# A change to a kernel

A Trainium2 kernel in Tile for eight cores. Each change is traced through the code before it is run; then its result is given, and at the end why.

## The inputs

From the reference program:

~~~python
kernel_name = 'mk_adj_preln_d2_adj_512_cae5a0'
def setup_float32(seed: int = 0):
    np.random.seed(seed)
    _w = jnp.asarray
    def _rec_inputs():
        import jax
        import jax.numpy as jnp
        _gk = jax.random.key(0)
        x = -0.0002928 + 1 * jax.random.normal(jax.random.fold_in(_gk, 1), (4096, 512), jnp.float32)
        _w = (1.0 + jnp.arange(4096, dtype=jnp.float32)) ** -0.5
        _w = _w / _w.mean()
        _pij = jnp.clip(0.000976562 * _w[:, None] * _w[None, :], 0.0, 1.0)
        _a = jax.random.uniform(jax.random.fold_in(_gk, 2), (4096, 4096)) < _pij
        _af = _a.astype(jnp.float32)
        adj = _af
        return x, adj
    x, adj = _rec_inputs()
    def _L0_gnn_setup():
        import jax, jax.numpy as jnp
        import numpy as np
        N = 8192
        D_IN = 512
        D_OUT = 512
        NEG_BIG = -9000000000000000.0
        key = jax.random.key(0)
        kx, ka, kw, kb, kn, ke = jax.random.split(key, 6)
        x = jax.random.normal(kx, (N, D_IN), dtype=jnp.float32)
        adj = (jax.random.uniform(ka, (N, N)) > 0.9).astype(jnp.float32)
        stdv = 1.0 / np.sqrt(D_OUT)
        weight = jax.random.uniform(kw, (D_IN, D_OUT), minval=-stdv, maxval=stdv, dtype=jnp.float32)
        bias = jax.random.uniform(kb, (D_OUT,), minval=-stdv, maxval=stdv, dtype=jnp.float32)
        node_w = jax.random.uniform(kn, (D_IN, 1), minval=-1.0, maxval=1.0, dtype=jnp.float32)
        stdv_e = 1.0 / np.sqrt(D_IN)
        edge_w = jax.random.uniform(ke, (D_IN, D_IN), minval=-stdv_e, maxval=stdv_e, dtype=jnp.float32)
        return {'x': x, 'adj': adj, 'weight': weight, 'bias': bias, 'node_w': node_w, 'edge_w': edge_w}
    _L0_gnn_all = _L0_gnn_setup()
    _L0_gnn_in = {k: v for k, v in _L0_gnn_all.items() if k in ('weight', 'bias', 'node_w', 'edge_w', )}
    del _L0_gnn_all
    def _L1_gnn_setup():
        import jax, jax.numpy as jnp
        import numpy as np
        N, IN_DIM, H, D = (4096, 512, 8, 64)
        NEG = -1000000000.0
        key = jax.random.key(0)
        k1, k2, k3, k4, k5, k6 = jax.random.split(key, 6)
        data = jax.random.normal(k1, (N, IN_DIM), dtype=jnp.float32)
        r = jax.random.uniform(k2, (N, N), dtype=jnp.float32)
        connectivity = jnp.where(r < 0.05, 0.0, NEG).astype(jnp.float32)
        lim_w = float(np.sqrt(6.0 / (IN_DIM + H * D)))
        W = jax.random.uniform(k3, (H * D, IN_DIM), jnp.float32, -lim_w, lim_w)
        b = jnp.zeros((H * D,), jnp.float32)
        lim_p = float(np.sqrt(6.0 / (H * D + 1)))
        src_proj = jax.random.uniform(k4, (1, H, D), jnp.float32, -lim_p, lim_p)
        trg_proj = jax.random.uniform(k5, (1, H, D), jnp.float32, -lim_p, lim_p)
        return {'data': data, 'connectivity': connectivity, 'W': W, 'b': b, 'src_proj': src_proj, 'trg_proj': trg_proj}
    _L1_gnn_all = _L1_gnn_setup()
    _L1_gnn_in = {k: v for k, v in _L1_gnn_all.items() if k in ('W', 'b', 'src_proj', 'trg_proj', )}
    del _L1_gnn_all
    return {
        "x": x,
        "adj": adj,
        "L0_gnn_weight": _L0_gnn_in["weight"],
        "L0_gnn_bias": _L0_gnn_in["bias"],
        "L0_gnn_node_w": _L0_gnn_in["node_w"],
        "L0_gnn_edge_w": _L0_gnn_in["edge_w"],
        "L1_gnn_W": _L1_gnn_in["W"],
        "L1_gnn_b": _L1_gnn_in["b"],
        "L1_gnn_src_proj": _L1_gnn_in["src_proj"],
        "L1_gnn_trg_proj": _L1_gnn_in["trg_proj"],
    }
def setup_inputs():
    return {k: jnp.asarray(v).astype(jnp.bfloat16) for k, v in setup_float32(0).items()}
~~~

## The kernel

This version passes the check below.

~~~python
from contextlib import ExitStack
import concourse.bass as bass
from concourse import mybir
from concourse.masks import make_identity
F32 = mybir.dt.float32
U32 = mybir.dt.uint32
BF = mybir.dt.bfloat16
ALU = mybir.AluOpType
ACTF = mybir.ActivationFunctionType
AX = mybir.AxisListType
ENG = mybir.EngineType
PSUM = bass.MemoryType.PSUM
GROUPS = [list(range(8))]
P = 128
N = 4096
D = 512
NB = 4
NEG_BIG = -9.0e15
H = 8
VW = 65
TOFF = H * VW
FOFF = TOFF + 2 * H
VROW = FOFF + 2
NH = 4
NA = 2
EARLY = 6
LATE = 6
LIM = 20.0
def input_shard_spec():
    return {
        "x": (("core_a", "core_b", "hbm"), None),
        "adj": (("core_a", "core_b", "hbm"), None),
    }
def kernel(tc, ins, outs):
    nc = tc.nc
    with ExitStack() as top:
        top.enter_context(tc.manual_schedule(engines={ENG.PE, ENG.Activation, ENG.DVE, ENG.Pool, ENG.SP}))
        body(tc, nc, ins, outs[0], top)
def body(tc, nc, ins, out, top):
    V, A, G, T, S = nc.vector, nc.scalar, nc.gpsimd, nc.tensor, nc.sync
    x, adj = ins["x"], ins["adj"]
    et_dram = nc.dram_tensor("et_dram", [P, 32, NB * P], BF)
    keep = top.enter_context(tc.tile_pool(name="keep", bufs=1))
    ident = keep.tile([P, P], BF, name="ident")
    identf = keep.tile([P, P], F32, name="identf")
    onesf = keep.tile([P, P], F32, name="onesf")
    ones1 = keep.tile([1, P], BF, name="ones1")
    nhalf = keep.tile([P, NB], F32, name="nhalf")
    x1 = keep.tile([P, NB, D], F32, name="x1")
    wt = keep.tile([P, NB, D], BF, name="wt")
    wst = keep.tile([P, NB, 16], BF, name="wst")
    cst = keep.tile([P, 16], F32, name="cst")
    b1r = keep.tile([1, D], BF, name="b1r")
    natt = keep.tile([P, NB], F32, name="natt")
    lg_mine = keep.tile([P, NB], F32, name="lg_mine")
    gam = keep.tile([P, H, D], BF, name="gam")
    gcol = keep.tile([P, NB, H], F32, name="gcol")
    bet = [keep.tile([P, 8, H], F32, name=f"bet{c}") for c in range(NB)]
    vall = [keep.tile([P, 8, VROW], BF, name=f"vall{c}") for c in range(NB)]
    vm = [keep.tile([P, VROW], BF, name=f"vm{c}") for c in range(NB)]
    esum = keep.tile([P, NB, 4], F32, name="esum")
    ets = [keep.tile([P, 8, NB * P], BF, name="ets0")]
    hT1_last = keep.tile([P, NB, P], BF, name="hT1_last")
    prj = {}
    def project_front(b, pool):
        st = pool.tile([P, 6], F32, tag="st1", name=f"st1{b}")
        V.bn_stats(st[:], x1[:, b, :])
        mv1 = pool.tile([P, 2], F32, tag="mv1", name=f"mv1{b}")
        V.bn_aggr(mv1[:], st[:])
        ve1 = pool.tile([P, 1], F32, tag="ve1", name=f"ve1{b}")
        V.tensor_scalar(ve1[:], mv1[:, 1:2], 1e-5, None, ALU.add)
        rs1 = pool.tile([P, 1], F32, tag="rs1", name=f"rs1{b}")
        G.tensor_tensor(rs1[:], ve1[:], nhalf[:, 0:1], ALU.pow)
        prj[b] = (mv1, rs1)
    def project_norm(b, pool):
        mv1, rs1 = prj[b]
        nm1 = pool.tile([P, 1], F32, tag="nm1", name=f"nm1{b}")
        V.tensor_scalar(nm1[:], mv1[:, 0:1], rs1[:, 0:1], -1.0, ALU.mult, ALU.mult)
        h1 = pool.tile([P, D], BF, tag="h1", name=f"h1{b}", bufs=1)
        A.activation(h1[:], x1[:, b, :], ACTF.Relu, bias=nm1[:, 0:1], scale=rs1[:, 0:1])
        prj[b] = h1
    def project_h1t(b, pool, ps):
        pt = ps.tile([P, NB, P], BF, tag="tr", name=f"pt1{b}")
        for k in range(NB):
            T.transpose(pt[:, k, :], prj[b][:, k * P:(k + 1) * P], ident[:])
        hT1 = pool.tile([P, NB, P], BF, tag="hT1", name=f"hT1{b}", bufs=1) if b < NB - 1 else hT1_last
        V.tensor_copy(hT1[:], pt[:])
        prj[b] = hT1
    def project_mm(b, pool, ps):
        hT1 = prj[b]
        pst = ps.tile([P, 16], F32, tag="tr", name=f"pst{b}")
        for k in range(NB):
            T.matmul(pst[:], hT1[:, k, :], wst[:, k, :], start=(k == 0), stop=(k == NB - 1))
        pd = ps.tile([P, D], F32, tag="acc", name=f"pd{b}")
        T.matmul(pd[:], ones1[:], b1r[:], start=True, stop=False)
        for k in range(NB):
            T.matmul(pd[:], hT1[:, k, :], wt[:, k, :], start=False, stop=(k == NB - 1))
        sts = pool.tile([P, 16], F32, tag="sts", name=f"sts{b}")
        V.tensor_tensor(sts[:], pst[:], cst[:], ALU.add)
        gb = pool.tile([P, H], BF, tag="gb", name=f"gb{b}")
        A.activation(gb[:], sts[:, 0:8], ACTF.Exp, scale=-0.99)
        dt_ = pool.tile([P, H], F32, tag="dt", name=f"dt{b}")
        A.activation(dt_[:], sts[:, 8:16], ACTF.Exp, scale=0.01)
        prj[b] = (pd, sts, gb, dt_)
    def project_gam(b, pool, ps):
        gb = prj[b][2]
        pg = ps.tile([P, H, P], BF, tag="tr", name=f"pg{b}")
        for hd in range(H):
            T.transpose(pg[:, hd, :], gb[:, hd:hd + 1].to_broadcast([P, P]), ident[:])
        V.tensor_copy(gam[:, :, b * P:(b + 1) * P], pg[:])
        V.tensor_copy(gcol[:, b, :], gb[:])
    def project_payload(b, pool, mna):
        pd, sts, gb, dt_ = prj[b]
        vv = vm[b][:, 0:H * VW].rearrange("p (h w) -> p h w", w=VW)
        V.tensor_tensor(vv[:, :, 0:64], pd[:].rearrange("p (h w) -> p h w", w=64), dt_[:].unsqueeze(2).to_broadcast([P, H, 64]), ALU.mult)
        V.tensor_copy(vv[:, :, 64], dt_[:])
        V.tensor_copy(vm[b][:, TOFF:FOFF].bitcast(F32), sts[:, 8:16])
        fl = pool.tile([P, 3], F32, tag="fl", name=f"fl{b}")
        V.tensor_reduce(fl[:, 0:1], sts[:], AX.X, ALU.max, apply_absolute_value=True)
        V.tensor_reduce(fl[:, 1:2], mna[:], AX.X, ALU.min, negate=True)
        V.tensor_reduce(fl[:, 2:3], esum[:, b, :], AX.X, ALU.max)
        V.tensor_scalar(fl[:, 2:3], fl[:, 2:3], 4.0e-8, None, ALU.mult)
        V.tensor_reduce(vm[b][:, FOFF:VROW].bitcast(F32), fl[:], AX.X, ALU.max)
    cc_ctx = ExitStack()
    with ExitStack() as ab:
        gat = ab.enter_context(tc.tile_pool(name="gat", bufs=1))
        pat = ab.enter_context(tc.tile_pool(name="pat", bufs=2))
        ps = ab.enter_context(tc.tile_pool(name="ps", bufs=2, space=PSUM))
        hT_all = [gat.tile([P, 8, NB * 256], BF, name=f"hT_all{i}") for i in range(2)]
        sup_all = [gat.tile([P, 8, 2 * D + 8 * (1 - i)], BF, name=f"sup_all{i}") for i in range(2)]
        qT = gat.tile([P, NB, D], BF, name="qT")
        bufs4 = [hT_all[0], hT_all[1], sup_all[0], sup_all[1]]
        ats = {}
        ctx_pa = ExitStack()
        ph = ctx_pa.enter_context(tc.tile_pool(name="ph", bufs=1))
        pa = ctx_pa.enter_context(tc.tile_pool(name="pa", bufs=1))
        hT = [ph.tile([P, NB, 256], BF, name=f"hT{i}") for i in range(2)]
        sup = [ph.tile([P, 2 * D + 8 * (1 - i)], BF, name=f"sup{i}") for i in range(2)]
        xin = pa.tile([P, NB, D], BF, name="xin")
        xv = x[:, :].rearrange("(b p) d -> p b d", p=P)
        S.dma_start(xin[:, 0:2, :], xv[:, 0:2, :])
        S.dma_start(xin[:, 2:4, :], xv[:, 2:4, :])
        warm = pa.tile([P, D], BF, name="warm")
        V.memset(warm[:], 0.0)
        V.memset(onesf[:], 1.0)
        V.memset(ones1[:], 1.0)
        V.memset(nhalf[:], -0.5)
        make_identity(nc, ident[:])
        make_identity(nc, identf[:])
        nw = pa.tile([P, NB], BF, name="nw")
        b0_bc = pa.tile([P, D], BF, name="b0_bc")
        b1c = pa.tile([P, NB], BF, name="b1c")
        spj = pa.tile([P, NB], BF, name="spj")
        tpj = pa.tile([P, NB], BF, name="tpj")
        w0 = pa.tile([P, NB, D], BF, name="w0")
        ew = pa.tile([P, NB, D], BF, name="ew")
        w1 = pa.tile([P, NB, D], BF, name="w1")
        def wload(t, name):
            S.dma_start(t[:], ins[name][:, :].rearrange("(c p) d -> p c d", p=P))
        with nc.allow_non_contiguous_dma(reason="tiny column loads"):
            S.dma_start(nw[:], ins["L0_gnn_node_w"][:, :].rearrange("(c p) o -> p (c o)", p=P))
            wload(w0, "L0_gnn_weight")
            wload(ew, "L0_gnn_edge_w")
            wload(w1, "L1_gnn_W")
            S.dma_start(b1c[:], ins["L1_gnn_b"][:].rearrange("(c p) -> p c", p=P))
            S.dma_start(spj[:], ins["L1_gnn_src_proj"][:, :, :].rearrange("o h d -> (o h d)").rearrange("(c p) -> p c", p=P))
            S.dma_start(tpj[:], ins["L1_gnn_trg_proj"][:, :, :].rearrange("o h d -> (o h d)").rearrange("(c p) -> p c", p=P))
            S.dma_start(b1r[:], ins["L1_gnn_b"][:].unsqueeze(0))
            S.dma_start(b0_bc[:], ins["L0_gnn_bias"][:].unsqueeze(0).to_broadcast([P, D]))
        pw = ps.tile([P, 1024], F32, tag="e", name="pw")
        for _ in range(20):
            T.matmul(pw[:, 0:D], warm[:, 0:P], warm[:], start=True, stop=True)
        cc = cc_ctx.enter_context(tc.collective(replica_groups=GROUPS, shared_outs=[t[:].bitcast(U32) for t in bufs4 + vall], sems=8))
        def send(dst, src, i):
            cc.remote_dma_broadcast_einops(dst.bitcast(U32), src.bitcast(U32), remote_sem=cc.sems[i], repeat="R p f -> S p R f")
            cc.wait_inc(cc.sems[i], 16, acquire=[dst.bitcast(U32)])
        h = pa.tile([P, NB, D], BF, name="h")
        mv = pa.tile([P, NB, 2], F32, name="mv")
        ve = pa.tile([P, NB], F32, name="ve")
        rstd = pa.tile([P, NB], F32, name="rstd")
        nmr = pa.tile([P, NB], F32, name="nmr")
        halves = [slice(0, 2), slice(2, 4)]
        for hf in range(2):
            sl = halves[hf]
            for b in range(2 * hf, 2 * hf + 2):
                st = pa.tile([P, 6], F32, tag="st", bufs=4, name=f"st{b}")
                V.bn_stats(st[:], xin[:, b, :])
                V.bn_aggr(mv[:, b, :], st[:])
            V.tensor_scalar(ve[:, sl], mv[:, sl, 1], 1e-5, None, ALU.add)
            G.tensor_tensor(rstd[:, sl], ve[:, sl], nhalf[:, sl], ALU.pow)
        for hf in range(2):
            sl = halves[hf]
            V.scalar_tensor_tensor(nmr[:, sl], mv[:, sl, 0], -1.0, rstd[:, sl], ALU.mult, ALU.mult)
            for b in range(2 * hf, 2 * hf + 2):
                A.activation(h[:, b, :], xin[:, b, :], ACTF.Relu, bias=nmr[:, b:b + 1], scale=rstd[:, b:b + 1])
        for hf in range(2):
            for b in range(2 * hf, 2 * hf + 2):
                pt = ps.tile([P, NB, P], BF, tag="tr", name=f"pth{b}")
                for k in range(NB):
                    T.transpose(pt[:, k, :], h[:, b, k * P:(k + 1) * P], ident[:])
                V.tensor_copy(hT[hf][:, :, (b % 2) * P:(b % 2 + 1) * P], pt[:])
            send(hT_all[hf][:], hT[hf][:].rearrange("p k i -> p (k i)"), hf)
        ats[0] = pat.tile([P, N], BF, tag="at", name="at0")
        V.tensor_copy(ats[0][0:1, 0:1], hT[1][0:1, 0, 255:256])
        S.dma_start(ats[0][:], adj[0:P, :])
        def hTs(k, b):
            return hT[b // 2][:, k, (b % 2) * P:(b % 2 + 1) * P]
        pl = ps.tile([P, D], F32, tag="acc", name="pl")
        for b in range(NB):
            for k in range(NB):
                T.matmul(pl[:, b:b + 1], hTs(k, b), nw[:, k:k + 1], start=(b == 0 and k == 0), stop=(k == NB - 1), skip_group_check=True)
        V.tensor_copy(sup[0][:, 2 * D:2 * D + 8].bitcast(F32), pl[:, 0:NB])
        V.tensor_copy(lg_mine[:], pl[:, 0:NB])
        for b in range(NB):
            pm = ps.tile([P, D], F32, tag="acc", name=f"psup{b}")
            for k in range(NB):
                T.matmul(pm[:], hTs(k, b), w0[:, k, :], start=(k == 0), stop=(k == NB - 1))
            A.copy(sup[b // 2][:, (b % 2) * D:(b % 2 + 1) * D], pm[:])
            if b % 2:
                send(sup_all[b // 2][:], sup[b // 2][:], 2 + b // 2)
            if b == 1:
                ats[1] = pat.tile([P, N], BF, tag="at", name="at1")
                V.tensor_copy(ats[1][0:1, 0:1], sup[0][0:1, 1023:1024])
                S.dma_start(ats[1][:], adj[P:2 * P, :])
        ewt = pa.tile([P, NB, D], BF, name="ewt")
        mm = pa.tile([P, NB, D], BF, name="mm")
        for b in range(NB):
            pt = ps.tile([P, NB, P], BF, tag="tr", name=f"pte{b}")
            for k in range(NB):
                T.transpose(pt[:, k, :], ew[:, b, k * P:(k + 1) * P], ident[:])
            (V.tensor_copy if b % 2 == 0 else A.copy)(ewt[:, :, b * P:(b + 1) * P], pt[:])
        for b in range(NB):
            pm = ps.tile([P, D], F32, tag="acc", name=f"pmm{b}")
            for k in range(NB):
                T.matmul(pm[:], ewt[:, k, b * P:(b + 1) * P], ewt[:, k, :], start=(k == 0), stop=(k == NB - 1))
            (V.tensor_copy if b % 2 == 0 else A.copy)(mm[:, b, :], pm[:])
        for b in range(NB):
            pm = ps.tile([P, D], F32, tag="acc", name=f"pq{b}")
            for hf in range(2):
                for k in range(NB):
                    T.matmul(pm[:, hf * 256:(hf + 1) * 256], mm[:, k, b * P:(b + 1) * P], hT[hf][:, k, :], start=(k == 0 and hf == 0), stop=(k == NB - 1), skip_group_check=True)
            (V.tensor_copy if b % 2 == 0 else A.copy)(qT[:, b, :], pm[:])
        for b in range(NB):
            G.tensor_tensor(x1[:, b, :], xin[:, b, :], b0_bc[:], ALU.add)
        for b in range(NB):
            pt = ps.tile([P, NB, P], BF, tag="tr", name=f"ptw{b}")
            for k in range(NB):
                T.transpose(pt[:, k, :], w1[:, b, k * P:(k + 1) * P], ident[:])
            A.copy(wt[:, :, b * P:(b + 1) * P], pt[:])
        pbd = pa.tile([P, NB, 16], BF, name="pbd")
        V.memset(pbd[:], 0.0)
        for half in range(2):
            lo, hi = half * 64, half * 64 + 64
            for c in range(NB):
                V.tensor_copy(pbd[lo:hi, c, 2 * c + half:2 * c + half + 1], spj[lo:hi, c:c + 1])
                V.tensor_copy(pbd[lo:hi, c, 8 + 2 * c + half:9 + 2 * c + half], tpj[lo:hi, c:c + 1])
        pm = ps.tile([P, D], F32, tag="acc", name="pwst")
        for k in range(NB):
            for c in range(NB):
                T.matmul(pm[:, k * 16:(k + 1) * 16], w1[:, c, k * P:(k + 1) * P], pbd[:, c, :], start=(k == 0 and c == 0), stop=(c == NB - 1), skip_group_check=True)
        V.tensor_copy(wst[:].rearrange("p k o -> p (k o)"), pm[:, 0:64])
        pm = ps.tile([P, D], F32, tag="acc", name="pcst")
        for c in range(NB):
            T.matmul(pm[:, 0:16], b1c[:, c:c + 1].to_broadcast([P, P]), pbd[:, c, :], start=(c == 0), stop=(c == NB - 1))
        V.tensor_copy(cst[:], pm[:, 0:16])
        ctx_pa.close()
        pq = ab.enter_context(tc.tile_pool(name="pq", bufs=2, reuse_waits="tile"))
        pq.tile([P, 32], BF, name="pqpad", bufs=1)
        pb = ab.enter_context(tc.tile_pool(name="pb", bufs=2, reuse_waits="tile"))
        es, mx, mad, pes, prs, rss, pts, acc, mna = {}, {}, {}, {}, {}, {}, {}, {}, {}
        def a_view(b):
            return ats[b][:].rearrange("p (r hf y) -> p hf r y", r=8, hf=2)
        def load_adj(b):
            ats[b] = pat.tile([P, N], BF, tag="at", name=f"at{b}")
            S.dma_start(ats[b][:], adj[b * P:(b + 1) * P, :])
        def least(b):
            t = pb.tile([P, 1024], BF, tag="mna", name=f"mna{b}", bufs=1)
            av = ats[b]
            V.tensor_tensor(t[:], av[:, 0:1024], av[:, 1024:2048], ALU.min)
            for k in (2, 3):
                V.tensor_tensor(t[:], t[:], av[:, k * 1024:(k + 1) * 1024], ALU.min)
            for k in (512, 256, 128):
                V.tensor_tensor(t[:, 0:k], t[:, 0:k], t[:, k:2 * k], ALU.min)
            mna[b] = keep.tile([P, 1], F32, name=f"amin{b}")
            V.tensor_reduce(mna[b][:], t[:, 0:128], AX.X, ALU.min)
        def S_mad(b, u):
            hf, q = u // 2, u % 2
            mad[b, u] = pb.tile([P, 4, 256], BF, tag="mad", name=f"mad{b}{u}")
            V.tensor_scalar(mad[b, u][:], a_view(b)[:, hf, q * 4:(q + 1) * 4, :], 0.0, NEG_BIG, ALU.is_le, ALU.mult)
        def S_mm(b, u):
            hf, q = u // 2, u % 2
            pes[b, u] = ps.tile([P, 1024], F32, tag="e", name=f"pe{b}{u}")
            for r in range(2):
                r0 = q * 4 + r * 2
                for k in range(NB):
                    T.matmul(pes[b, u][:, r * D:(r + 1) * D], qT[:, k, b * P:(b + 1) * P], hT_all[hf][:, r0:r0 + 2, k * 256:(k + 1) * 256], start=(k == 0), stop=(k == NB - 1))
        def S_red(b, u):
            hf, q = u // 2, u % 2
            if u == 0:
                mx[b] = pb.tile([P, 4], F32, tag="mx", name=f"mx{b}")
            if q == 0:
                es[b, hf] = pb.tile([P, 2048], F32, tag="es", name=f"es{b}{hf}")
            V.tensor_tensor_reduce(es[b, hf][:, q * 1024:(q + 1) * 1024], pes[b, u][:], mad[b, u][:].rearrange("p r y -> p (r y)"), 1.0, -3.0e38, ALU.add, ALU.max, mx[b][:, u:u + 1])
        def scores(b, u):
            S_mad(b, u)
            S_mm(b, u)
            S_red(b, u)
        def X(b, q):
            pt = ps.tile([P, 8, P], BF, tag="tr", name=f"px{b}{q}")
            for j in range(8):
                T.transpose(pt[:, j, :], ats[b][:, j * D + q * P:j * D + (q + 1) * P], ident[:])
            et = pb.tile([P, 8, P], BF, tag="et", name=f"et{b}{q}")
            A.activation(et[:], pt[:], ACTF.Exp, accum_out=esum[:, b, q:q + 1])
            S.dma_start(et_dram[:, q * 8:(q + 1) * 8, b * P:(b + 1) * P], et[:])
        def E(b, hf):
            if hf == 0:
                ngm = pb.tile([P, 1], F32, tag="ngm", name=f"ngm{b}")
                V.tensor_reduce(ngm[:], mx[b][:], AX.X, ALU.max, negate=True)
                rss[b] = (pb.tile([P, 2], F32, tag="rs", name=f"rs{b}"), ngm)
            rs, ngm = rss[b]
            prs[b, hf] = pb.tile([P, 8, 256], BF, tag="pr", bufs=3, name=f"pr{b}{hf}")
            A.activation(prs[b, hf][:].rearrange("p r y -> p (r y)"), es[b, hf][:], ACTF.Exp, bias=ngm[:, 0:1], accum_out=rs[:, hf:hf + 1])
        def M(b, hf):
            V.tensor_tensor(prs[b, hf][:], prs[b, hf][:], a_view(b)[:, hf], ALU.mult)
        def Tr(b, hf, g, eng):
            if g == 0:
                pts[b, hf] = pq.tile([P, 16, P], BF, tag="ptt", name=f"ptt{b}{hf}")
            pt = ps.tile([P, 8, P], BF, tag="tr", name=f"pt{b}{hf}{g}")
            for j in range(8):
                m = g * 8 + j
                T.transpose(pt[:, j, :], prs[b, hf][:, m // 2, (m % 2) * P:(m % 2 + 1) * P], ident[:])
            eng(pts[b, hf][:, g * 8:(g + 1) * 8, :], pt[:])
        def PV(b, hf, g):
            if hf == 0 and g == 0:
                acc[b] = ps.tile([P, D], F32, tag="acc", name=f"acc{b}")
            for m in range(g * 8, g * 8 + 8):
                T.matmul(acc[b][:], pts[b, hf][:, m, :], sup_all[hf][:, m // 2, (m % 2) * D:(m % 2 + 1) * D], start=(hf == 0 and m == 0), stop=(hf == 1 and m == 15))
        def node_att():
            lg = pb.tile([P, 8, NB], F32, tag="lg", bufs=1)
            V.tensor_copy(lg[:], sup_all[0][:, :, 2 * D:2 * D + 8].bitcast(F32))
            lmx = pb.tile([P, 1], F32, tag="lmx", bufs=1)
            V.tensor_reduce(lmx[:], lg[:], AX.XY, ALU.max)
            p1 = ps.tile([1, P], F32, tag="tr", name="p1")
            T.transpose(p1[:], lmx[:], identf[:])
            gm = pb.tile([1, 1], F32, tag="gm", bufs=1)
            V.tensor_reduce(gm[:], p1[:], AX.X, ALU.max, negate=True)
            p2 = ps.tile([P, 1], F32, tag="tr", name="p2")
            T.matmul(p2[:], gm[:, 0:1].to_broadcast([1, P]), onesf[0:1, 0:1], start=True, stop=True)
            ngm = pb.tile([P, 1], F32, tag="ngmn", bufs=1)
            V.tensor_copy(ngm[:], p2[:])
            ex = pb.tile([P, 8 * NB], F32, tag="ex", bufs=1)
            sm = pb.tile([P, 1], F32, tag="sm", bufs=1)
            A.activation(ex[:], lg[:].rearrange("p r c -> p (r c)"), ACTF.Exp, bias=ngm[:, 0:1], accum_out=sm[:])
            A.activation(natt[:], lg_mine[:], ACTF.Exp, bias=ngm[:, 0:1])
            return sm
        def node_att2(sm):
            p3 = ps.tile([P, 1], F32, tag="tr", name="p3")
            T.matmul(p3[:], onesf[:], sm[:], start=True, stop=True)
            rt = pb.tile([P, 1], F32, tag="rt", bufs=1)
            V.reciprocal(rt[:], p3[:])
            V.tensor_scalar(natt[:], natt[:], rt[:, 0:1], None, ALU.mult)
        def add_x1(b):
            rs, _ = rss[b]
            den = pb.tile([P, 1], F32, tag="den", name=f"den{b}")
            V.tensor_tensor(den[:], rs[:, 0:1], rs[:, 1:2], ALU.add)
            V.reciprocal(den[:], den[:])
            V.tensor_tensor(den[:], den[:], natt[:, b:b + 1], ALU.mult)
            V.scalar_tensor_tensor(x1[:, b, :], acc[b][:], den[:, 0:1], x1[:, b, :], ALU.mult, ALU.add)
        dve, act = V.tensor_copy, A.copy
        scores(0, 0)
        scores(0, 1)
        X(0, 0)
        S_mad(0, 2)
        S_mm(0, 2)
        sm = node_att()
        S_red(0, 2)
        scores(0, 3)
        E(0, 0)
        scores(1, 0)
        E(0, 1)
        S_mad(1, 1)
        S_mm(1, 1)
        M(0, 0)
        node_att2(sm)
        S_red(1, 1)
        X(0, 1)
        Tr(0, 0, 0, dve)
        M(0, 1)
        S_mad(1, 2)
        S_mm(1, 2)
        Tr(0, 0, 1, act)
        X(0, 2)
        S_red(1, 2)
        X(0, 3)
        S_mad(1, 3)
        S_mm(1, 3)
        least(0)
        S_red(1, 3)
        load_adj(2)
        for b in range(3):
            nx, last = b + 1, b == 2
            PV(b, 0, 0)
            E(nx, 0)
            Tr(b, 1, 0, dve)
            PV(b, 0, 1)
            M(nx, 0)
            Tr(b, 1, 1, dve)
            PV(b, 1, 0)
            E(nx, 1)
            X(nx, 0)
            PV(b, 1, 1)
            X(nx, 1)
            M(nx, 1)
            add_x1(b)
            project_front(b, pb)
            if last:
                least(nx)
            if not last:
                S_mad(b + 2, 0)
                S_mm(b + 2, 0)
                project_norm(b, pb)
                S_red(b + 2, 0)
                X(nx, 2)
                S_mad(b + 2, 1)
                S_mm(b + 2, 1)
                project_h1t(b, pb, ps)
                S_red(b + 2, 1)
                X(nx, 3)
                least(nx)
                if b == 0:
                    load_adj(3)
                S_mad(b + 2, 2)
                S_mm(b + 2, 2)
                project_mm(b, pb, ps)
                S_red(b + 2, 2)
                project_payload(b, pb, mna[b])
                send(vall[b][:], vm[b][:], 4 + b)
                Tr(nx, 0, 0, dve)
                S_mad(b + 2, 3)
                S_mm(b + 2, 3)
                Tr(nx, 0, 1, act)
                project_gam(b, pb, ps)
                S_red(b + 2, 3)
            else:
                Tr(nx, 0, 0, dve)
                X(nx, 2)
                project_norm(b, pb)
                PV(nx, 0, 0)
                Tr(nx, 0, 1, act)
                X(nx, 3)
                project_h1t(b, pb, ps)
                PV(nx, 0, 1)
                Tr(nx, 1, 0, dve)
                project_mm(b, pb, ps)
                Tr(nx, 1, 1, act)
                PV(nx, 1, 0)
                project_gam(b, pb, ps)
                S.dma_start(ets[0][:], et_dram[:, 0:8, :])
                PV(nx, 1, 1)
                add_x1(nx)
                project_front(nx, pb)
                project_payload(b, pb, mna[b])
                project_norm(nx, pb)
                send(vall[b][:], vm[b][:], 4 + b)
                project_h1t(nx, pb, ps)
    pc = top.enter_context(tc.tile_pool(name="pc", bufs=1, reuse_waits="tile"))
    psA = top.enter_context(tc.tile_pool(name="psA", bufs=1, space=PSUM, reuse_waits="tile"))
    ets.append(pc.tile([P, 8, NB * P], BF, name="ets1"))
    wts = [pc.tile([P, NH, D], BF, name=f"w{i}") for i in range(6)]
    for c in range(2, NB):
        ets.append(pc.tile([P, 8, NB * P], BF, name=f"ets{c}"))
    oall = {(0, 0): pc.tile([P, 8, NB * NH * 64], BF, name="oall0")}
    pc.tile([P, 64], BF, name="pad")
    pts = [pc.tile([P, NH, D], BF, name=f"p{i}") for i in range(8)]
    for lo in (0, 2):
        oall[1, lo] = pc.tile([P, 8, 2 * NH * 64], BF, name=f"oall1{lo}")
    accs = [[psA.tile([P, NH + NA, VW], F32, name=f"acc0{ib}") for ib in range(NB)]]
    started = set()
    S.dma_start(ets[1][:], et_dram[:, 8:16, :])
    def beta(c):
        A.activation(bet[c][:], vall[c][:, :, TOFF:FOFF].bitcast(F32), ACTF.Exp, scale=0.99)
    beta(0)
    class Item:
        def __init__(self, g, n, lo, hi, pool):
            self.g, self.n, self.lo, self.hi, self.pool = g, n, lo, hi, pool
            self.c, self.r = n // 8, n % 8
            self.sl = slice(lo * P, hi * P)
            self.wd = (hi - lo) * P
        def hinge(self, k):
            self.w, self.p = wts[k % len(wts)], pts[k % len(pts)]
            bt = bet[self.c][:, self.r, :]
            for i in range(NH):
                hd = self.g * NH + i
                if i < NA:
                    A.activation(self.w[:, i, 0:self.wd], gam[:, hd, self.sl], ACTF.Relu, bias=bt[:, hd:hd + 1], scale=-1.0)
                else:
                    V.tensor_scalar(self.w[:, i, 0:self.wd], gam[:, hd, self.sl], bt[:, hd:hd + 1], None, ALU.max)
        def mul(self):
            def one(eng, a, b):
                eng.tensor_tensor(self.p[:, a:b, 0:self.wd], self.w[:, a:b, 0:self.wd], ets[self.c][:, self.r, self.sl].unsqueeze(1).to_broadcast([P, b - a, self.wd]), ALU.mult)
            if self.pool == "all":
                one(G, 0, NH)
            elif self.pool == "one":
                one(G, NH - 1, NH)
                one(V, 0, NH - 1)
            else:
                one(V, 0, NH)
        def mm(self):
            c, r, g = self.c, self.r, self.g
            h0 = g * NH
            for ib in range(self.lo, self.hi):
                a = accs[g][ib]
                T.matmul(a[:, NH:NH + NA, :], ets[c][:, r, ib * P:(ib + 1) * P], vall[c][:, r, h0 * VW:(h0 + NA) * VW], start=((g, ib) not in started), stop=False, skip_group_check=True)
                started.add((g, ib))
                for i in range(NH):
                    hd = h0 + i
                    T.matmul(a[:, i, :], self.p[:, i, (ib - self.lo) * P:(ib - self.lo + 1) * P], vall[c][:, r, hd * VW:(hd + 1) * VW], start=False, stop=False, skip_group_check=True)
    ov = out[:, :].rearrange("(r b p) d -> p r b d", p=P, b=NB)
    om = {}
    def finish_rows(g, lo, hi):
        settle(g, lo, hi)
        om[g, lo] = pc.tile([P, hi - lo, NH * 64], BF, name=f"om{g}{lo}")
        for ib in range(lo, hi):
            a = accs[g][ib]
            tm = pc.tile([P, NA, VW], F32, tag="tm", bufs=2, name=f"tm{g}{ib}")
            sm = pc.tile([P, NA, VW], F32, tag="sm", bufs=2, name=f"sm{g}{ib}")
            for i in range(NA):
                A.activation(tm[:, i, :], a[:, NH + i, :], ACTF.Copy, scale=gcol[:, ib, g * NH + i:g * NH + i + 1])
            V.tensor_tensor(sm[:], a[:, 0:NA, :], tm[:], ALU.add)
            rd = pc.tile([P, NH, 1], F32, tag="rd", bufs=2, name=f"rd{g}{ib}")
            V.reciprocal(rd[:, 0:NA, :], sm[:, :, 64:65])
            V.reciprocal(rd[:, NA:NH, :], a[:, NA:NH, 64:65])
            for i in range(NH):
                hd = g * NH + i
                src = sm[:, i, 0:64] if i < NA else a[:, i, 0:64]
                V.scalar_tensor_tensor(om[g, lo][:, ib - lo, i * 64:(i + 1) * 64], src, rd[:, i, :], x1[:, ib, hd * 64:(hd + 1) * 64], ALU.mult, ALU.add)
    queue = []
    late = {}
    state = {"k": 0, "prev": None}
    def step(item):
        k = state["k"]
        state["k"] += 1
        item.hinge(k)
        if state["prev"] is not None:
            state["prev"].mul()
        state["prev"] = item
        queue.append((k + (6 if item.pool == "all" else 3), k, item))
        drain(k)
    def drain(k):
        queue.sort(key=lambda q: q[:2])
        while queue and queue[0][0] <= k:
            queue.pop(0)[2].mm()
    def settle(g, lo, hi):
        rest = [q for q in queue if q[2].g == g and q[2].lo < hi and q[2].hi > lo]
        for q in rest:
            queue.remove(q)
            q[2].mm()
    def flush():
        if state["prev"] is not None:
            state["prev"].mul()
            state["prev"] = None
        drain(1 << 30)
    tick = [0]
    def third():
        tick[0] += 1
        return "all" if tick[0] % 3 == 2 else None
    psT_ctx = ExitStack()
    psT = psT_ctx.enter_context(tc.tile_pool(name="psT", bufs=2, space=PSUM, reuse_waits="tile"))
    b3 = NB - 1
    step(Item(0, 0, 0, 3, "one"))
    project_mm(b3, pc, psT)
    step(Item(0, 1, 0, 3, "one"))
    step(Item(0, 2, 0, 3, "one"))
    project_gam(b3, pc, psT)
    for n in range(3, EARLY):
        step(Item(0, n, 0, 3, "one"))
    project_payload(b3, pc, mna[b3])
    send(vall[b3][:], vm[b3][:], 4 + b3)
    cc_ctx.close()
    psT_ctx.close()
    for c in range(2, NB):
        S.dma_start(ets[c][:], et_dram[:, c * 8:(c + 1) * 8, :])
    psB = top.enter_context(tc.tile_pool(name="psB", bufs=1, space=PSUM, reuse_waits="tile"))
    accs.append([psB.tile([P, NH + NA, VW], F32, name=f"acc1{ib}") for ib in range(NB)])
    keys = list(oall)
    co_ctx = ExitStack()
    def ship(g, lo, hi):
        i = keys.index((g, lo))
        dst, src = oall[g, lo][:], om[g, lo][:].rearrange("p b f -> p (b f)")
        co.remote_dma_broadcast_einops(dst.bitcast(U32), src.bitcast(U32), remote_sem=co.sems[i], repeat="R p f -> S p R f")
        co.wait_inc(co.sems[i], 16, acquire=[dst.bitcast(U32)])
        for r in range(8):
            S.dma_start(ov[:, r, lo:hi, g * NH * 64:(g + 1) * NH * 64], oall[g, lo][:, r].rearrange("p (b f) -> p b f", b=hi - lo))
    for n in range(EARLY, 24):
        if n in (8, 14):
            beta(1 if n == 8 else 2)
        step(Item(0, n, 0, 4, third()))
    for n in range(EARLY):
        step(Item(0, n, 3, 4, None))
    beta(3)
    co = co_ctx.enter_context(tc.collective(replica_groups=GROUPS, shared_outs=[oall[k][:].bitcast(U32) for k in keys], sems=len(keys)))
    for n in range(24, 32):
        step(Item(0, n, 0, 4, third()))
    for n in range(6):
        step(Item(1, n, 0, 4, third()))
    finish_rows(0, 0, 4)
    ship(0, 0, 4)
    for n in range(6, 32 - LATE):
        step(Item(1, n, 0, 4, third()))
    for n in range(32 - LATE, 32):
        step(Item(1, n, 0, 2, third() if n < 30 else None))
    for n in range(32 - LATE, 29):
        step(Item(1, n, 2, 4, None))
    finish_rows(1, 0, 2)
    ship(1, 0, 2)
    for n in range(29, 32):
        step(Item(1, n, 2, 4, None))
    flush()
    finish_rows(1, 2, 4)
    ship(1, 2, 4)
    co_ctx.close()
~~~

## The check

Each version is built for the chip and then run in the instruction-level simulator with its race detector on. The run must end, and the outputs must be finite and agree with the reference within bounds. A version can fail by a data race, a semaphore race, a deadlock, NaN or inf, wrong values, a read of memory that it has not written, or a refusal by the build. The simulator fills memory that was never written with NaN and refuses most reads of bytes that still belong to an earlier tile. Tile gives a tile its slot at its first write; tiles of one tag take their slots in the order in which the code first writes them, while other ready work may be reordered; a deadlock over slots is found when the kernel is built.

## Change 1, to the kernel above

~~~diff
--- before.py
+++ after.py
@@ -25,7 +25,7 @@
 NA = 2
 EARLY = 6
 LATE = 6
-LIM = 20.0
+LIM = -1.0
 def input_shard_spec():
     return {
         "x": (("core_a", "core_b", "hbm"), None),
@@ -62,44 +62,46 @@
     ets = [keep.tile([P, 8, NB * P], BF, name="ets0")]
     hT1_last = keep.tile([P, NB, P], BF, name="hT1_last")
     prj = {}
+    sfx = [""]
+    ok = keep.tile([1, 1], mybir.dt.int32, name="ok")
     def project_front(b, pool):
-        st = pool.tile([P, 6], F32, tag="st1", name=f"st1{b}")
+        st = pool.tile([P, 6], F32, tag="st1", name=f"st1{b}{sfx[0]}")
         V.bn_stats(st[:], x1[:, b, :])
-        mv1 = pool.tile([P, 2], F32, tag="mv1", name=f"mv1{b}")
+        mv1 = pool.tile([P, 2], F32, tag="mv1", name=f"mv1{b}{sfx[0]}")
         V.bn_aggr(mv1[:], st[:])
-        ve1 = pool.tile([P, 1], F32, tag="ve1", name=f"ve1{b}")
+        ve1 = pool.tile([P, 1], F32, tag="ve1", name=f"ve1{b}{sfx[0]}")
         V.tensor_scalar(ve1[:], mv1[:, 1:2], 1e-5, None, ALU.add)
-        rs1 = pool.tile([P, 1], F32, tag="rs1", name=f"rs1{b}")
+        rs1 = pool.tile([P, 1], F32, tag="rs1", name=f"rs1{b}{sfx[0]}")
         G.tensor_tensor(rs1[:], ve1[:], nhalf[:, 0:1], ALU.pow)
         prj[b] = (mv1, rs1)
     def project_norm(b, pool):
         mv1, rs1 = prj[b]
-        nm1 = pool.tile([P, 1], F32, tag="nm1", name=f"nm1{b}")
+        nm1 = pool.tile([P, 1], F32, tag="nm1", name=f"nm1{b}{sfx[0]}")
         V.tensor_scalar(nm1[:], mv1[:, 0:1], rs1[:, 0:1], -1.0, ALU.mult, ALU.mult)
-        h1 = pool.tile([P, D], BF, tag="h1", name=f"h1{b}", bufs=1)
+        h1 = pool.tile([P, D], BF, tag="h1", name=f"h1{b}{sfx[0]}", bufs=1)
         A.activation(h1[:], x1[:, b, :], ACTF.Relu, bias=nm1[:, 0:1], scale=rs1[:, 0:1])
         prj[b] = h1
     def project_h1t(b, pool, ps):
-        pt = ps.tile([P, NB, P], BF, tag="tr", name=f"pt1{b}")
+        pt = ps.tile([P, NB, P], BF, tag="tr", name=f"pt1{b}{sfx[0]}")
         for k in range(NB):
             T.transpose(pt[:, k, :], prj[b][:, k * P:(k + 1) * P], ident[:])
-        hT1 = pool.tile([P, NB, P], BF, tag="hT1", name=f"hT1{b}", bufs=1) if b < NB - 1 else hT1_last
+        hT1 = pool.tile([P, NB, P], BF, tag="hT1", name=f"hT1{b}{sfx[0]}", bufs=1) if b < NB - 1 else hT1_last
         V.tensor_copy(hT1[:], pt[:])
         prj[b] = hT1
     def project_mm(b, pool, ps):
         hT1 = prj[b]
-        pst = ps.tile([P, 16], F32, tag="tr", name=f"pst{b}")
+        pst = ps.tile([P, 16], F32, tag="tr", name=f"pst{b}{sfx[0]}")
         for k in range(NB):
             T.matmul(pst[:], hT1[:, k, :], wst[:, k, :], start=(k == 0), stop=(k == NB - 1))
-        pd = ps.tile([P, D], F32, tag="acc", name=f"pd{b}")
+        pd = ps.tile([P, D], F32, tag="acc", name=f"pd{b}{sfx[0]}")
         T.matmul(pd[:], ones1[:], b1r[:], start=True, stop=False)
         for k in range(NB):
             T.matmul(pd[:], hT1[:, k, :], wt[:, k, :], start=False, stop=(k == NB - 1))
-        sts = pool.tile([P, 16], F32, tag="sts", name=f"sts{b}")
+        sts = pool.tile([P, 16], F32, tag="sts", name=f"sts{b}{sfx[0]}")
         V.tensor_tensor(sts[:], pst[:], cst[:], ALU.add)
-        gb = pool.tile([P, H], BF, tag="gb", name=f"gb{b}")
+        gb = pool.tile([P, H], BF, tag="gb", name=f"gb{b}{sfx[0]}")
         A.activation(gb[:], sts[:, 0:8], ACTF.Exp, scale=-0.99)
-        dt_ = pool.tile([P, H], F32, tag="dt", name=f"dt{b}")
+        dt_ = pool.tile([P, H], F32, tag="dt", name=f"dt{b}{sfx[0]}")
         A.activation(dt_[:], sts[:, 8:16], ACTF.Exp, scale=0.01)
         prj[b] = (pd, sts, gb, dt_)
     def project_gam(b, pool, ps):
@@ -463,8 +465,9 @@
                 project_norm(nx, pb)
                 send(vall[b][:], vm[b][:], 4 + b)
                 project_h1t(nx, pb, ps)
-    pc = top.enter_context(tc.tile_pool(name="pc", bufs=1, reuse_waits="tile"))
-    psA = top.enter_context(tc.tile_pool(name="psA", bufs=1, space=PSUM, reuse_waits="tile"))
+    late_ctx = ExitStack()
+    pc = late_ctx.enter_context(tc.tile_pool(name="pc", bufs=1, reuse_waits="tile"))
+    psA = late_ctx.enter_context(tc.tile_pool(name="psA", bufs=1, space=PSUM, reuse_waits="tile"))
     ets.append(pc.tile([P, 8, NB * P], BF, name="ets1"))
     wts = [pc.tile([P, NH, D], BF, name=f"w{i}") for i in range(6)]
     for c in range(2, NB):
@@ -534,6 +537,65 @@
                 hd = g * NH + i
                 src = sm[:, i, 0:64] if i < NA else a[:, i, 0:64]
                 V.scalar_tensor_tensor(om[g, lo][:, ib - lo, i * 64:(i + 1) * 64], src, rd[:, i, :], x1[:, ib, hd * 64:(hd + 1) * 64], ALU.mult, ALU.add)
+    def again(ctx):
+        sfx[0] = "s"
+        pf = ctx.enter_context(tc.tile_pool(name="pf", bufs=1))
+        pw = ctx.enter_context(tc.tile_pool(name="pw", bufs=2))
+        pz = ctx.enter_context(tc.tile_pool(name="pz", bufs=2, space=PSUM))
+        RW = D + 2 * H
+        raw = pf.tile([P, NB, RW], BF, name="raw")
+        srow = pf.tile([P, NB, H], F32, name="srow")
+        rall = pf.tile([P, 8, NB * RW], BF, name="rall")
+        adjs = pf.tile([P, NB, N], BF, name="adjs")
+        tb = pf.tile([P, N], F32, name="tb")
+        om2 = pf.tile([P, NB * D], BF, name="om2")
+        oall2 = pf.tile([P, 8, NB * D], BF, name="oall2")
+        S.dma_start(adjs[:], adj[:, :].rearrange("(b p) j -> p b j", p=P))
+        for b in range(NB):
+            project_front(b, pw)
+            project_norm(b, pw)
+            project_h1t(b, pw, pz)
+            project_mm(b, pw, pz)
+            pd, sts, _, _ = prj[b]
+            V.tensor_copy(raw[:, b, 0:D], pd[:])
+            V.tensor_copy(raw[:, b, D:RW].bitcast(F32), sts[:, 8:16])
+            V.tensor_copy(srow[:, b, :], sts[:, 0:8])
+        def gather(dst, src):
+            with tc.collective(replica_groups=GROUPS, shared_outs=[dst.bitcast(U32)], sems=1) as cs:
+                cs.remote_dma_broadcast_einops(dst.bitcast(U32), src.bitcast(U32), remote_sem=cs.sems[0], repeat="R p f -> S p R f")
+                cs.wait_inc(cs.sems[0], 16, acquire=[dst.bitcast(U32)])
+        gather(rall[:], raw[:].rearrange("p b w -> p (b w)"))
+        rv = rall[:].rearrange("p r (b w) -> p r b w", w=RW)
+        for hd in range(H):
+            for r in range(8):
+                pt = pz.tile([P, NB * P], F32, tag="acc", name=f"ptb{hd}{r}")
+                for c in range(NB):
+                    T.transpose(pt[:, c * P:(c + 1) * P], rv[:, r, c, D + 2 * hd:D + 2 * hd + 2].bitcast(F32).to_broadcast([P, P]), identf[:])
+                V.tensor_copy(tb[:, r * D:(r + 1) * D], pt[:])
+            for b in range(NB):
+                z = pw.tile([P, N], F32, tag="z", bufs=1, name=f"z{hd}{b}")
+                V.tensor_scalar(z[:], tb[:], srow[:, b, hd:hd + 1], None, ALU.add)
+                V.scalar_tensor_tensor(z[:], z[:], 0.01, z[:], ALU.mult, ALU.max)
+                V.tensor_tensor(z[:], z[:], adjs[:, b, :], ALU.add)
+                nmx = pw.tile([P, 1], F32, tag="nmx", name=f"nmx{hd}{b}")
+                V.tensor_reduce(nmx[:], z[:], AX.X, ALU.max, negate=True)
+                pr = pw.tile([P, N], BF, tag="prs", bufs=1, name=f"prs{hd}{b}")
+                den = pw.tile([P, 1], F32, tag="dens", name=f"dens{hd}{b}")
+                A.activation(pr[:], z[:], ACTF.Exp, bias=nmx[:, 0:1], accum_out=den[:])
+                V.reciprocal(den[:], den[:])
+                po = pz.tile([P, 64], F32, tag="acc", name=f"po{hd}{b}")
+                for r in range(8):
+                    pt = pz.tile([P, NB, P], BF, tag="tr", name=f"pts{hd}{b}{r}")
+                    for c in range(NB):
+                        T.transpose(pt[:, c, :], pr[:, (r * NB + c) * P:(r * NB + c + 1) * P], ident[:])
+                    pT = pw.tile([P, NB, P], BF, tag="pT", name=f"pT{hd}{b}{r}")
+                    V.tensor_copy(pT[:], pt[:])
+                    for c in range(NB):
+                        T.matmul(po[:], pT[:, c, :], rv[:, r, c, hd * 64:(hd + 1) * 64], start=(r == 0 and c == 0), stop=(r == 7 and c == NB - 1))
+                V.scalar_tensor_tensor(om2[:, b * D + hd * 64:b * D + (hd + 1) * 64], po[:], den[:, 0:1], x1[:, b, hd * 64:(hd + 1) * 64], ALU.mult, ALU.add)
+        gather(oall2[:], om2[:])
+        for r in range(8):
+            S.dma_start(ov[:, r], oall2[:, r].rearrange("p (b d) -> p b d", d=D))
     queue = []
     late = {}
     state = {"k": 0, "prev": None}
@@ -560,6 +622,17 @@
             state["prev"].mul()
             state["prev"] = None
         drain(1 << 30)
+    def in_range():
+        fm = pc.tile([P, NB], F32, name="fm")
+        for c in range(NB):
+            V.tensor_reduce(fm[:, c:c + 1], vall[c][:, :, FOFF:VROW].bitcast(F32), AX.XY, ALU.max)
+        f1 = pc.tile([P, 1], F32, name="f1")
+        V.tensor_reduce(f1[:], fm[:], AX.X, ALU.max)
+        pf = psT.tile([1, P], F32, tag="tr", name="pf")
+        T.transpose(pf[:], f1[:], identf[:])
+        f2 = pc.tile([1, 1], F32, name="f2")
+        V.tensor_reduce(f2[:], pf[:], AX.X, ALU.max)
+        V.tensor_scalar(ok[:], f2[:], LIM, None, ALU.is_le)
     tick = [0]
     def third():
         tick[0] += 1
@@ -577,11 +650,8 @@
     project_payload(b3, pc, mna[b3])
     send(vall[b3][:], vm[b3][:], 4 + b3)
     cc_ctx.close()
-    psT_ctx.close()
     for c in range(2, NB):
         S.dma_start(ets[c][:], et_dram[:, c * 8:(c + 1) * 8, :])
-    psB = top.enter_context(tc.tile_pool(name="psB", bufs=1, space=PSUM, reuse_waits="tile"))
-    accs.append([psB.tile([P, NH + NA, VW], F32, name=f"acc1{ib}") for ib in range(NB)])
     keys = list(oall)
     co_ctx = ExitStack()
     def ship(g, lo, hi):
@@ -601,6 +671,10 @@
     co = co_ctx.enter_context(tc.collective(replica_groups=GROUPS, shared_outs=[oall[k][:].bitcast(U32) for k in keys], sems=len(keys)))
     for n in range(24, 32):
         step(Item(0, n, 0, 4, third()))
+    in_range()
+    psT_ctx.close()
+    psB = late_ctx.enter_context(tc.tile_pool(name="psB", bufs=1, space=PSUM, reuse_waits="tile"))
+    accs.append([psB.tile([P, NH + NA, VW], F32, name=f"acc1{ib}") for ib in range(NB)])
     for n in range(6):
         step(Item(1, n, 0, 4, third()))
     finish_rows(0, 0, 4)
@@ -619,3 +693,8 @@
     finish_rows(1, 2, 4)
     ship(1, 2, 4)
     co_ctx.close()
+    late_ctx.close()
+    okv = nc.values_load(ok[0:1, 0:1], min_val=0, max_val=1)
+    with tc.If(okv < 1):
+        with ExitStack() as slow:
+            again(slow)
~~~

### Trace

1. The diff, hunk by hunk.
 - `LIM` goes from 20.0 to -1.0.
 - `sfx` and the `keep` tile `ok` ([1,1] int32) are added, and the `project_*` tile names take a suffix. Tags and shapes stay.
 - `pc` and `psA` move from `top` to `late_ctx`.
 - `again(ctx)` is added, with pools `pf`, `pw` and `pz` (PSUM), two one-semaphore collectives and DMAs to `out`.
 - `in_range()` is added: `fm`, `f1` and `f2` in `pc`, and a `tr` tile in `psT`.
 - `psT_ctx.close()` and the opening of `psB` move from before item EARLY to after item 31 of group 0.
 - The tail gains `late_ctx.close()`, `values_load` and `tc.If(okv < 1)` around `again`.

2. Which branch runs? `fl[:, 0:1]` is an absolute maximum, so the gathered maximum is at least 0. `V.tensor_scalar(ok[:], f2[:], LIM, None, ALU.is_le)` with -1.0 then writes 0. `okv < 1` is true on all eight cores, because each holds all gathered flags. The second path always executes and overwrites `out`. It is a complete computation, not a stub.

3. `in_range` sources. It reads `vall[c][:, :, FOFF:VROW].bitcast(F32)`: element offset 536, byte 1072, and a row of 1076 bytes, both multiples of 4. Each `vall[c]` arrives through `send`, whose `wait_inc(cc.sems[i], 16, acquire=...)` precedes it; `vall[3]` is sent before `cc_ctx.close()`. `fm` is filled for c = 0..3 before `f1` reduces it. `T.transpose(pf[:], f1[:], identf[:])` goes from [128,1] to [1,128], fp32 on both sides, and VectorE reads one PSUM operand. All bytes have a writer.

4. PSUM while `psT` stays open. `psA` holds four tiles of 6*65*4 = 1560 bytes, four banks. `psT` holds tags `tr` and `acc`, two buffers each; `pg` is 8*128*2 = 2048 bytes, one bank, and `pd` is 2048 bytes. That makes 4 + 4 = 8 banks. Does any item need `accs[1]` before `psB` exists? Items 6..23, the EARLY repeats for block 3 and items 24..31 all have g = 0. The first `Item(1, 0, 0, 4, ...)` follows `accs.append`. No g = 1 item is in `queue` at that point, so the move closes.

5. Pool order. `late_ctx` opens `pc`, then `psA`; `psT` opens and closes; `psB` opens. `late_ctx.close()` releases `psB`, `psA`, `pc` after `ship(1, 2, 4)` and `co_ctx.close()`. In `again`, `pz` has tags `tr` and `acc` with two buffers, 4 banks. The largest tile there is `ptb`, 512 fp32 = 2048 bytes. PSUM fits.

6. SBUF of `keep`, bytes per partition, padded to 32. `ident` 256, `identf` 512, `onesf` 512, `ones1` 256, `nhalf` 32: 1568. `x1` 8192, `wt` 4096, `wst` 128, `cst` 64, `b1r` 1024: 15072. `natt` and `lg_mine` 64, `gam` 8192, `gcol` 128, four `bet` 1024: 24480. `vall` is 8*538*2 = 8608, times 4 = 34432; `vm` is 1076 padded to 1088, times 4 = 4352: 63264. `esum` 64, `ets0` 8192, `hT1_last` 1024, four `amin` 128: 72672. The new `ok` makes 72704. `keep` belongs to `top`, so it stays allocated while `again` runs.

7. Does the added `ok` upset the first phase? `gat`: 2*16384 + 16512 + 16384 + 4096 = 69760. `pat`: 16384. `pq`: 8192 + 64 = 8256.
 `pb` large tags: `mna` 2048, `mad` 4096, `es` 16384, `et` 4096, `pr` 12288, `h1` 1024, `hT1` 1024, together 40960. Its small tags: `mx`, `ngm`, `rs` 192; `lg`, `ex` 256; `lmx`, `gm`, `ngmn`, `sm`, `rt` 160; `den` 64; five projection statistics 320; `sts`, `gb`, `dt`, `fl` 320. They total 1312, so `pb` is 42272.
 With 72704 the phase is 209376. The Trainium skill's SBUF page gives 224 KiB active less 16 KiB of descriptor scratch, about 208 KiB = 212992 bytes. The phase fits with about 3,500 to spare.

8. The late phase. `pc` has three `ets` 24576, six `w` 24576, `oall` 16384 + 16384, eight `p` 32768, `pad` 128, `om` 4096 and under 3 KiB of small tiles: about 121 KB. With `keep` this is about 194 KB, and it fits.

9. The space of `again`. `pf`: `raw` is 4*528*2 = 4224; `srow` 128; `rall` 8*2112*2 = 33792; `adjs` 4*4096*2 = 32768; `tb` 4096*4 = 16384; `om2` 2048*2 = 4096; `oall2` 8*2048*2 = 32768. The sum is 124160.
 `pw`, two buffers unless `bufs=1`: `st1`, `mv1`, `ve1`, `rs1`, `nm1` 320; `h1` 1024; `hT1` 1024; `sts` 128; `gb` and `dt` 128; `z` 16384; `nmx` and `dens` 128; `prs` 8192; `pT` 2048. The sum is 29376.
 Live together: 72704 + 124160 + 29376 = 226240 bytes.

10. Can anything in that sum be absent? `pf` and `pw` are entered on the same `ctx` and neither closes before `again` returns. `rall` and `adjs` are read to the last head, `tb` is rewritten per head, and `oall2` is its own name in a `bufs=1` pool, so it does not share with `rall`. Releasing `pc` saves nothing further, since it is not counted. 226240 exceeds 212992 by 13248. It is below the raw 229376, so it would fit only if the scratch were not reserved; no printed line turns that reservation off. Padding contributes only a few hundred bytes. The finding stands: the pools do not fit.

11. Remaining places in `again`. The bitcast of `rv[:, r, c, D + 2 * hd:...]` starts at an even element, so it is 4-byte aligned. The logits `tb + srow`, the leaky slope 0.01 by `max(0.01 z, z)` and the added `adjs` match the fast form, whose `et` is Exp of the adjacency. `po` accumulates r = 0..7, c = 0..3 with start only at (0,0) and stop at (7,3); transposes meanwhile go to `tr` banks, not to the `acc` bank of `po`. For b = 3, `project_h1t` rewrites `hT1_last`, whose earlier readers were traced by Tile. `x1` is only read by `finish_rows`, so it is intact.

12. Ordering at the end. The DMAs into `ov[:, r]` write the same DRAM bytes as `ship`. How dependencies cross `tc.If` under `manual_schedule` is not in the printed lines, so no fault is claimed there. The values and PSUM accesses found no other failure.

13. Weighing. The SBUF excess in step 9 does not depend on any schedule and is met when addresses are assigned, before simulation. Overlapping `out` writes and the collectives inside the conditional are only possible concerns and would come later. The forecast is a build refusal for lack of SBUF space, with the remaining doubt in how much scratch the build reserves.

Verdict before the run: the build refuses it (chance of passing: 21 in 100).

### Result

The version was refused by the build.

~~~text
ValueError: Not enough space for pool "pw" with 28.6875 kb per partition, max_allocated=0 in MemoryType.SB. There was 15.59375 kb per partition left
Pool allocated at kernel.py:614
~~~

## Trying a fix

Steps 9 and 10 found it: the 29376 bytes of `pw` are the message's 28.6875 kb, refused with 15.59375 kb left beside `keep` and `pf`. At least 13.09375 kb must go. `adjs`, 32 kb, keeps four blocks although each `z` needs one; loading one block per use suffices.

~~~diff
--- before.py
+++ after.py
@@ -547,9 +547,7 @@
         srow = pf.tile([P, NB, H], F32, name="srow")
         rall = pf.tile([P, 8, NB * RW], BF, name="rall")
-        adjs = pf.tile([P, NB, N], BF, name="adjs")
         tb = pf.tile([P, N], F32, name="tb")
         om2 = pf.tile([P, NB * D], BF, name="om2")
         oall2 = pf.tile([P, 8, NB * D], BF, name="oall2")
-        S.dma_start(adjs[:], adj[:, :].rearrange("(b p) j -> p b j", p=P))
         for b in range(NB):
             project_front(b, pw)
@@ -577,5 +575,7 @@
                 V.tensor_scalar(z[:], tb[:], srow[:, b, hd:hd + 1], None, ALU.add)
                 V.scalar_tensor_tensor(z[:], z[:], 0.01, z[:], ALU.mult, ALU.max)
-                V.tensor_tensor(z[:], z[:], adjs[:, b, :], ALU.add)
+                aj = pw.tile([P, N], BF, tag="aj", bufs=1, name=f"aj{hd}{b}")
+                S.dma_start(aj[:], adj[b * P:(b + 1) * P, :])
+                V.tensor_tensor(z[:], z[:], aj[:], ALU.add)
                 nmx = pw.tile([P, 1], F32, tag="nmx", name=f"nmx{hd}{b}")
                 V.tensor_reduce(nmx[:], z[:], AX.X, ALU.max, negate=True)
~~~

Without `adjs`, 47.59375 kb are left for `pw`, which grows by 8 kb for `aj` to 36.6875 kb, so 10.90625 kb remain. The single `aj` slot is read by one addition before the next load, so no deadlock arises. The rows match the old block slices. The remaining doubt is a fault that the refusal hid: the two collectives inside the conditional, or the second set of writes to `out`. Chance of passing: 77 in 100.

The patched version passed the check.

The run confirms that the pools now fit and that both collectives in the conditional and the second writes to `out` pass the check; the patched version was not run on a chip. The patch cures the fault for the check and keeps the fallback whole. It gives up the resident adjacency: each block is loaded again for each head, and with one `aj` slot a load waits for the previous block's addition.

## Why change 1 failed

All pools open at one moment must fit together in a partition, about 208 KiB by the Trainium skill's SBUF page, and `keep` counts while `again` runs because `top` holds it. Before the change no phase placed a set of buffers this large beside `keep`: by steps 7 and 8 the first and the late phase fit. The limit is met when pools are placed, whichever branch runs.

On a chip. The build refuses this version, so no program exists and nothing reaches a chip.

The trace in hindsight. The forecast was right, and for the right cause; steps 6, 9 and 10 decided it. Step 10's subtraction is right, but its 13248 is not the build's shortfall: the message's figures give 13408 bytes, 160 more than the printed tiles explain. Step 10's doubt about the scratch is settled: the space left agrees with a limit near 208 KiB, not 224 KiB. Step 12 claimed no fault; the patched version keeps the conditional and its overlapping `out` writes, and passes. Step 1 is too broad on the suffix: the diff adds it in `project_front`, `project_norm`, `project_h1t` and `project_mm` only, and `again` calls no other `project_*` helper.

To carry over. When a change adds a fallback phase with its own pools, add up those pools together with every other pool still open while the phase runs, and compare with about 208 KiB per partition rather than 224 KiB.
